# A change to a kernel

A Trainium2 kernel in raw Bass. Each change is traced through the code before it is run; then its result is given, and at the end why.

## The inputs

From the reference program:

~~~python
kernel_name = 'mk_adaln_d1_jaxref_r8_c516b9'
~~~

The reference program's inputs, by name, type and shape:

~~~text
L0_attn_x: float32 [2, 512, 256]
L0_attn_in_proj_w: float32 [1288, 256]
L0_attn_conv_w: float32 [768, 1, 4]
L0_attn_conv_b: float32 [768]
L0_attn_A_log: float32 [8]
L0_attn_D: float32 [8]
L0_attn_dt_bias: float32 [8]
L0_attn_norm_w: float32 [512]
L0_attn_out_proj_w: float32 [256, 512]
L0_ffn_Wg: float32 [256, 8]
L0_ffn_W1: float32 [8, 256, 352]
L0_ffn_W3: float32 [8, 256, 352]
L0_ffn_W2: float32 [8, 352, 256]
L0_ffn_sw1: float32 [256, 352]
L0_ffn_sw3: float32 [256, 352]
L0_ffn_sw2: float32 [352, 256]
L0_c: float32 [2, 256]
L0_wmod: float32 [256, 1536]
~~~

## The kernel

This version passes the check below. Parts that the changes do not touch are left out, as marked.

~~~python
from contextlib import ExitStack
import concourse.bass as bass
from concourse import mybir
P = 128
D = 256
KD = D // P
NB = 2
L = 512
NT = NB * L // P
TB = L // P
DI = 512
MD = DI // P
NH = 8
HD = DI // NH
NS = 128
Q = 64
NQ = P // Q
TAPS = 4
MC = MD + 2
DPROJ = 2 * DI + 2 * NS + NH
NE = 8
EB = 4
CAP = NB * L // NE
HID = 352
JH = 3
HJ = [0, P, HID - P]
DUP = HJ[1] + P - HJ[2]
EPS = 1e-5
C_CW = 0
C_CB = C_CW + MC * TAPS
C_NW = C_CB + MC
C_D = C_NW + MD
C_AL = C_D + MD
C_DB = C_AL + NH
C_C = C_DB + NH
C_WG = C_C + KD * NB
NPACK = C_WG + KD * NE
SA, CA, GA, SB, CB, GB = range(6)
def build(nc, x, in_w, out_w, pack, wmod, w1, w3, w2, sw1, sw3, sw2, out):
    f32, bf16, i32 = mybir.dt.float32, mybir.dt.bfloat16, mybir.dt.int32
    ALU, ACT, AX = mybir.AluOpType, mybir.ActivationFunctionType, mybir.AxisListType
    mod_rows = nc.dram_tensor("mod_rows", (6 * NB * KD, P), f32, kind="Internal").ap()
    xd = nc.dram_tensor("xd", (NE * CAP + NB * L, D), f32, kind="Internal").ap()
    oe = nc.dram_tensor("oe", (NE * CAP, D), f32, kind="Internal").ap()
    with ExitStack() as ctx:
        def sb(name, shape, dt=f32):
            return ctx.enter_context(nc.sbuf_tensor(name, shape, dt))
        def sem(name):
            return ctx.enter_context(nc.semaphore(name))
        ident = sb("ident", [P, P])
        ones = sb("ones", [P, P])
        le = sb("le", [P, Q])
        le2 = sb("le2", [P, P])
        gt2 = sb("gt2", [P, P])
        half = sb("half", [P, NQ, P])
        le_b = sb("le_b", [P, P], bf16)
        ones_b = sb("ones_b", [P, P], bf16)
# ... lines 58 to 74 left out
        sc = sb("sc", [P, KD * NB])
        mcol = sb("mcol", [P, 6 * NB * KD])
        msgn = sb("msgn", [P, 2, NB * KD])
        mabs = sb("mabs", [P, 2, NB * KD])
        mrow_sb = sb("mrow_sb", [6 * NB * KD, P])
        mrow = sb("mrow", [P, 4, NB, D])
        wog = sb("wog", [P, NB, MD, D])
# ... lines 82 to 94 left out
        acc = sb("acc", [P, 3, L])
        xcT = sb("xcT", [P, MC, NB * L])
        zs = sb("zs", [P, MD, NB * L])
        NDT = NT * NH
# ... lines 99 to 152 left out
        bank = [ctx.enter_context(nc.psum_tensor(f"bank{i}", [P, 512], f32))[:, :] for i in range(8)]
        SEG, XY, BG, YD, YOFF, MISC = 0, 2, 3, 4, 5, 7
        ST = [1, 6]
        proj_bank = [2, 3, 4, 5]
        mc_ps = bank[6][:, 0:24]
        mt_ps = bank[6][0:24, 128:256]
        dt_ps = bank[7][:, 0:NDT]
        out_ps = bank[MISC][:, 0:D]
# ... lines 161 to 171 left out
        s_pack, s_x = sem("pack_in"), [sem("x0_in"), sem("x1_in")]
        s_wma, s_wmb = sem("wmod_a_in"), sem("wmod_b_in")
        s_winx, s_winz = sem("winx_in"), sem("winz_in")
        s_wo, s_shw, s_sh2 = sem("wo_in"), sem("shared_up_in"), sem("shared_down_in")
        s_ew = [sem(f"expert{e}_in") for e in range(NE)]
        s_rowout, s_rowin = sem("mod_rows_out"), sem("mod_rows_in")
        s_zeroed, s_scat, s_xg = sem("xd_zeroed"), sem("scattered"), sem("slots_in")
        s_oeout, s_gath, s_out = sem("expert_out"), [sem(f"gathered{t}") for t in range(NT)], sem("stored")
        s_pc, s_const = sem("pool_chain"), sem("constants")
        s_rstd, s_expa, s_en = sem("rstd"), sem("exp_a"), sem("exp_neg")
        s_al, s_xdd, s_sdec, s_yg = sem("a_masked"), sem("x_decayed"), sem("state_decayed"), sem("y_gated")
        s_rr, s_rstd2, s_shg, s_pad = sem("rrms"), sem("rstd2"), sem("shared_gated"), sem("w2_pads")
        s_sc, s_hT, s_tap, s_xc, s_zs = sem("silu_c"), sem("hT"), sem("first_tap"), sem("conv_silu"), sem("z_silu")
        s_mrow, s_dec, s_l, s_btok = sem("mod_rows_sb"), sem("decays"), sem("decay_matrix"), sem("b_tokens")
        s_sq, s_h2T = sem("y_squared"), sem("h2T")
        s_sg, s_xdT, s_ex = sem("up_silu"), sem("slots_T"), sem("gate_exp")
        s_vc = sem("vector_chain")
        s_ve, s_xn, s_mcol, s_conv = sem("variance"), sem("x_normed"), sem("mod_cols"), sem("conv_done")
        s_nabs, s_dt, s_wog = sem("neg_abs"), sem("time_steps"), sem("wo_gated")
        s_m, s_xdt, s_gm = sem("m_matrix"), sem("x_dt"), sem("g_masked")
        s_yoffe, s_y, s_st = sem("yoff_scaled"), sem("y_sum"), sem("states")
        s_ydx, s_rv, s_x1, s_ve2, s_h2 = sem("y_plus_dx"), sem("mean_square"), sem("x1"), sem("variance2"), sem("h2_rows")
        s_sh, s_oh, s_dest, s_gate = sem("logits_shifted"), sem("one_hot"), sem("slots"), sem("gates")
        s_act, s_oes, s_fin = sem("up_act"), sem("expert_rows"), sem("final_rows")
        p_mc, p_mt, p_hT, p_dt, p_proj = sem("p_mod_cols"), sem("p_mod_rows"), sem("p_hT"), sem("p_dt"), sem("p_proj")
        p_small, p_xtok, p_bg, p_seg = sem("p_small"), sem("p_x_tokens"), sem("p_b_g"), sem("p_seg")
        p_yd, p_yoff, p_st, p_yT, p_out = sem("p_y_diag"), sem("p_y_off"), sem("p_state"), sem("p_yT"), sem("p_out")
        p_h2T, p_lg, p_pos = sem("p_h2T"), sem("p_logits"), sem("p_positions")
        p_up, p_xdT, p_dn, p_sd = sem("p_up"), sem("p_slots_T"), sem("p_down"), sem("p_shared_down")
        block = ctx.enter_context(nc.Block())
        def tok(c):
            return slice(c * P, (c + 1) * P)
        def seq(b):
            return slice(b * L, (b + 1) * L)
        def decays_before(c, q):
            return NQ * c + q + 1 - (c // TB + 1)
        UPS = [("shared", b, j) for b in range(NB) for j in range(JH)] + [("expert", e, 0) for e in range(NE)]
        NSH = NB * JH
        @block.sync
        def _(sp):
            sp.dma_start(pk[:, :], pack).then_inc(s_pack, 16)
            xv = x.rearrange("b (t p) d -> p (b t) d", p=P)
            wmv = wmod.rearrange("(k p) n -> p k n", p=P)
            wiv = in_w.rearrange("(k p) n -> p k n", p=P)
            sp.dma_start(xs[:, 0:TB, :], xv[:, 0:TB, :]).then_inc(s_x[0], 16)
            sp.dma_start(wm[:, :, 0:2 * D], wmv[:, :, 0:2 * D]).then_inc(s_wma, 16)
            sp.dma_start(win[:, :, DI:DPROJ], wiv[:, :, DI:DPROJ]).then_inc(s_winx, 16)
            sp.dma_start(xs[:, TB:NT, :], xv[:, TB:NT, :]).then_inc(s_x[1], 16)
            sp.dma_start(wm[:, :, 2 * D:6 * D], wmv[:, :, 2 * D:6 * D]).then_inc(s_wmb, 16)
            sp.dma_start(win[:, :, 0:DI], wiv[:, :, 0:DI]).then_inc(s_winz, 16)
            sp.dma_start(wo[:, :, :], out_w.rearrange("(m p) n -> p m n", p=P)).then_inc(s_wo, 16)
            sp.wait_ge(s_mrow, 1)
            sp.dma_start(mod_rows, mrow_sb[:, :]).then_inc(s_rowout, 16)
            sp.dma_start(shw1[:, :, :], sw1.rearrange("(k p) n -> p k n", p=P)).then_inc(s_shw, 16)
            sp.dma_start(shw3[:, :, :], sw3.rearrange("(k p) n -> p k n", p=P)).then_inc(s_shw, 16)
            sp.wait_ge(s_rowout, 16)
            sp.dma_start(mrow[:, :, :, :].rearrange("p a b d -> p (a b d)"),
                         mod_rows[GA * NB * KD:6 * NB * KD, :].rearrange("r n -> (r n)")
                         .partition_broadcast(P)).then_inc(s_rowin, 16)
            sp.dma_start(shw2[:, 0:2, :], sw2[0:2 * P, :].rearrange("(j p) n -> p j n", p=P)).then_inc(s_sh2, 16)
            sp.dma_start(shw2[DUP:P, 2, :], sw2[2 * P:HID, :]).then_inc(s_sh2, 16)
            sp.wait_ge(s_const, 1)
            for e in range(NE):
                sp.dma_start(xd[e * CAP:(e + 1) * CAP, :], zero[:, :]).then_inc(s_zeroed, 16)
            sp.wait_ge(s_pad, 1)
            def load_expert(e):
                q = e % EB
                if e >= EB:
                    sp.wait_ge(p_dn, e - EB + 1)
                sp.dma_start(ew1[:, q, :, :], w1[e].rearrange("(k p) n -> p k n", p=P)).then_inc(s_ew[e], 16)
                sp.dma_start(ew3[:, q, :, :], w3[e].rearrange("(k p) n -> p k n", p=P)).then_inc(s_ew[e], 16)
                sp.dma_start(ew2[:, q, 0:2, :], w2[e, 0:2 * P, :].rearrange("(j p) n -> p j n", p=P)).then_inc(s_ew[e], 16)
                sp.dma_start(ew2[DUP:P, q, 2, :], w2[e, 2 * P:HID, :]).then_inc(s_ew[e], 16)
# ... lines 245 to 262 left out
        def _(pool):
            chained = [0]
            def then_wait(ins):
                chained[0] += 1
                ins.then_inc(s_pc, 1)
                pool.wait_ge(s_pc, chained[0])
# ... lines 269 to 272 left out
            pool.memset(ones[:, :], 1.0)
            pool.memset(half[:, :, :], 1.0)
            then_wait(pool.memset(ident[:, :], 0.0))
            pool.affine_select(out=ident[:, :], in_=ident[:, :], compare_op=ALU.not_equal, fill=1.0,
                               base=0, pattern=[[-1, P]], channel_multiplier=1)
            pool.affine_select(out=le_b[:, :], in_=ones[:, :], compare_op=ALU.is_ge, fill=0.0,
# ... lines 279 to 283 left out
            pool.affine_select(out=gt2v, in_=onev, compare_op=ALU.is_gt, fill=0.0, base=0,
                               pattern=[[-Q, NQ], [-1, Q]], channel_multiplier=1)
            then_wait(pool.affine_select(out=half[:, :, :], in_=half[:, :, :], compare_op=ALU.is_ge, fill=0.0,
                                         base=0, pattern=[[-Q, NQ], [0, P]], channel_multiplier=1))
            pool.affine_select(out=gt2v, in_=gt2v, compare_op=ALU.is_ge, fill=0.0, base=Q - 1,
                               pattern=[[Q, NQ], [0, Q]], channel_multiplier=-1)
            pool.affine_select(out=half[:, :, :], in_=half[:, :, :], compare_op=ALU.is_ge, fill=0.0, base=Q - 1,
                               pattern=[[Q, NQ], [0, P]], channel_multiplier=-1)
            then_wait(pool.affine_select(out=le2v, in_=le2v, compare_op=ALU.is_ge, fill=0.0, base=0,
# ... lines 293 to 310 left out
            def masked_a(c):
                if c >= 2:
                    pool.wait_ge(p_seg, c - 1)
                pool.tensor_tensor(al[:, c % 2, :, :], le[:, :].unsqueeze(1).to_broadcast([P, NH, Q]),
                                   a[:, c, :].unsqueeze(2).to_broadcast([P, NH, Q]), ALU.mult).then_inc(s_al, 1)
            def rest_decay(c):
                pool.wait_ge(s_xdt, c + 1)
                pool.wait_ge(s_dec, c // TB + 1)
                if c >= 2:
                    pool.wait_ge(p_st, NQ * (c - 1))
                pool.tensor_tensor(xdd[:, c % 2, :].rearrange("p (h d) -> p h d", h=NH),
                                   xdt[:, c % 2, :].rearrange("p (h d) -> p h d", h=NH),
                                   dec[:, c // TB, 1, c % TB, :].unsqueeze(2).to_broadcast([P, NH, HD]),
                                   ALU.mult).then_inc(s_xdd, 1)
            def decayed_state(c, q):
                if c % TB == 0 and q == 0:
                    return
                pool.wait_ge(s_st, NQ * c + q)
                before = st[:, c % 2, 0, :] if q else st[:, (c - 1) % 2, NQ - 1, :]
                pool.tensor_tensor(stdec[:, q, :].rearrange("p (h d) -> p h d", h=NH),
                                   before.rearrange("p (h d) -> p h d", h=NH),
                                   dec[:, c // TB, 2 + q, c % TB, :].unsqueeze(2).to_broadcast([P, NH, HD]),
                                   ALU.mult).then_inc(s_sdec, 1)
            def gated(c):
                pool.wait_ge(s_ydx, c + 1)
                pool.wait_ge(s_zs, MD * (c // TB + 1))
                if c >= 2:
                    pool.wait_ge(p_out, c - 1)
                pool.tensor_tensor(yg[:, c % 2, :, :], ydx[:, c % 2, :, :], zs[:, :, tok(c)], ALU.mult).then_inc(s_yg, 1)
# ... lines 340 to 352 left out
            def rrms(c):
                pool.wait_ge(s_rv, c + 1)
                pool.tensor_tensor(rr[:, c:c + 1], rv[:, c:c + 1], neg_half[:, 0:1], ALU.pow).then_inc(s_rr, 1)
            def norm2(c):
                pool.wait_ge(s_ve2, c + 1)
                pool.tensor_tensor(rstd2[:, c:c + 1], ve2[:, c:c + 1], neg_half[:, 0:1], ALU.pow).then_inc(s_rstd2, 1)
            def scatter(b):
                pool.wait_ge(s_dest, b + 1)
                pool.wait_ge(s_zeroed, 16 * NE)
                for t in range(b * TB, (b + 1) * TB):
                    pool.indirect_dma_start(out=xd, out_offset=bass.IndirectOffsetOnAxis(ap=dest[:, t:t + 1], axis=0),
                                            in_=h2[:, t, :], in_offset=None).then_inc(s_scat, 16)
            for c in range(NT + 3):
                if c + 1 < NT:
                    rest_decay(c + 1)
                    decayed_state(c + 1, 0)
                if c + 2 < NT:
                    masked_a(c + 2)
                if 0 <= c - 2 < NT:
                    rrms(c - 2)
                if c + 1 < NT:
                    decayed_state(c + 1, 1)
                if 0 <= c - 1 < NT:
                    gated(c - 1)
                if 0 <= c - 2 < NT:
                    norm2(c - 2)
                if c == NT + 1:
                    scatter(0)
            scatter(1)
            pool.wait_ge(s_oeout, 16 * NE)
            for t in range(NT):
                pool.indirect_dma_start(out=gath[:, t, :], out_offset=None, in_=oe,
                                        in_offset=bass.IndirectOffsetOnAxis(ap=src[:, t:t + 1], axis=0)).then_inc(s_gath[t], 16)
        @block.scalar
        def _(act):
            act.wait_ge(s_pack, 16)
            act.activation(sc[:, :], pk[:, C_C:C_C + KD * NB], ACT.Silu).then_inc(s_sc, 1)
            act.wait_ge(s_mcol, 1)
            def hT_out(b):
                for k in range(KD):
                    act.wait_ge(p_hT, KD * b + k + 1)
                    act.activation(hT[:, k, seq(b)], bank[k], ACT.Identity,
                                   bias=mcol[:, (SA * NB + b) * KD + k:(SA * NB + b) * KD + k + 1],
                                   scale=mcol[:, (CA * NB + b) * KD + k:(CA * NB + b) * KD + k + 1]).then_inc(s_hT, 1)
            def first_tap(b, m):
                n, i = b * (MC + MD) + m, b * MC + m
                act.wait_ge(p_proj, n + 1)
                if i >= 3:
                    act.wait_ge(s_xc, i - 2)
                act.activation(acc[:, i % 3, :], bank[proj_bank[n % 4]], ACT.Identity,
                               bias=pk[:, C_CB + m:C_CB + m + 1],
                               scale=pk[:, C_CW + m * TAPS + TAPS - 1:C_CW + m * TAPS + TAPS]).then_inc(s_tap, 1)
            def conv_silu(b, m):
                i = b * MC + m
                act.wait_ge(s_conv, i + 1)
                act.activation(xcT[:, m, seq(b)], acc[:, i % 3, :], ACT.Silu).then_inc(s_xc, 1)
            def z_silu(b, m):
                n = b * (MC + MD) + MC + m
                act.wait_ge(p_proj, n + 1)
                act.activation(zs[:, m, seq(b)], bank[proj_bank[n % 4]], ACT.Silu).then_inc(s_zs, 1)
            hT_out(0)
            for b in range(NB):
                first_tap(b, 0)
                first_tap(b, 1)
                if b == 0:
                    hT_out(1)
                for m in range(2, MC):
                    conv_silu(b, m - 2)
                    first_tap(b, m)
                if b == 0:
                    act.wait_ge(p_mt, 1)
                    act.activation(mrow_sb[:, :], mt_ps, ACT.Copy).then_inc(s_mrow, 1)
                conv_silu(b, MC - 2)
                z_silu(b, 0)
                conv_silu(b, MC - 1)
                for m in range(1, MD):
                    z_silu(b, m)
            def decays(b):
                act.wait_ge(p_small, b + 1)
                act.activation(dec[:, b, :, :, :].rearrange("p q t h -> p (q t h)"), small_ps, ACT.Exp).then_inc(s_dec, 1)
            def decay_matrix(c):
                act.wait_ge(p_seg, c + 1)
                if c >= 2:
                    act.wait_ge(p_yd, c - 1)
                act.activation(lm[:, c % 2, :, :].rearrange("p h l -> p (h l)"),
                               bank[SEG], ACT.Exp).then_inc(s_l, 1)
            def b_tokens(c):
                act.wait_ge(p_bg, c + 1)
                if c >= 2:
                    act.wait_ge(p_st, NQ * (c - 1))
                act.activation(btok[:, c % 2, :], b_ps, ACT.Copy).then_inc(s_btok, 1)
            decays(0)
            b_tokens(0)
            decay_matrix(0)
            for c in range(NT + 4):
                if c + 1 < NT:
                    if (c + 1) % TB == 0:
                        decays((c + 1) // TB)
                    b_tokens(c + 1)
                    decay_matrix(c + 1)
                if 0 <= c - 1 < NT:
                    act.wait_ge(s_yg, c)
                    if c - 1 >= 2:
                        act.wait_ge(p_out, c - 2)
                    act.activation(sq[:, (c - 1) % 2, :, :].rearrange("p m n -> p (m n)"),
                                   yg[:, (c - 1) % 2, :, :].rearrange("p m n -> p (m n)"), ACT.Square).then_inc(s_sq, 1)
                if 0 <= c - 3 < NT:
                    t = c - 3
                    act.wait_ge(p_h2T, t + 1)
                    act.activation(h2T[:, :, tok(t)], h2T_ps.rearrange("p (k n) -> p k n", k=KD), ACT.Copy).then_inc(s_h2T, 1)
            def up_silu(u):
                kind, e, j = UPS[u]
                act.wait_ge(p_up, u + 1)
                if u >= 2:
                    act.wait_ge(s_act, u - 1)
                n = L if kind == "shared" else JH * P
                act.activation(sg[:, u % 2, 0:n], bank[up_bank[u % 2][0]][:, 0:n], ACT.Silu).then_inc(s_sg, 1)
            def slots_T(e):
                act.wait_ge(p_xdT, e + 1)
                if e >= 2:
                    act.wait_ge(p_up, NSH + e - 1)
                act.activation(xdT[:, e % 2, :, :].rearrange("p k n -> p (k n)"),
                               bank[xdT_bank[e % 2]][:, 0:KD * P], ACT.Copy).then_inc(s_xdT, 1)
            for u in range(NSH):
                up_silu(u)
            slots_T(0)
            for e in range(NE):
                if e + 1 < NE:
                    slots_T(e + 1)
                up_silu(NSH + e)
            act.wait_ge(s_sh, NB)
            act.activation(ex[:, :, :].rearrange("p t e -> p (t e)"), sh[:, :, :].rearrange("p t e -> p (t e)"),
                           ACT.Exp).then_inc(s_ex, 1)
        @block.vector
        def _(dve):
            vec = nc.vector
            chained = [0]
            def then_wait(ins):
                chained[0] += 1
                ins.then_inc(s_vc, 1)
                dve.wait_ge(s_vc, chained[0])
            def norm1(b):
                dve.wait_ge(s_x[b], 16)
                for t in range(b * TB, (b + 1) * TB):
                    then_wait(vec.bn_stats(stats[:, :], xs[:, t, :]))
                    then_wait(vec.bn_aggr(mv[:, t, :], stats[:, :]))
                bt = slice(b * TB, (b + 1) * TB)
                vec.tensor_scalar(ve[:, bt], mv[:, bt, 1], EPS, None, ALU.add).then_inc(s_ve, 1)
                dve.wait_ge(s_rstd, b + 1)
                for t in range(b * TB, (b + 1) * TB):
                    vec.tensor_scalar(xn[:, t, :], xs[:, t, :], mv[:, t, 0:1], rstd[:, t:t + 1],
                                      ALU.subtract, ALU.mult).then_inc(s_xn, 1)
            norm1(0)
            for half in range(2):
                dve.wait_ge(p_mc, half + 1)
                n = 2 if half == 0 else 4
                q0 = 0 if half == 0 else 2
                then_wait(vec.tensor_copy(
                    mcol[:, q0 * 4:(q0 + n) * 4].rearrange("p (q b k) -> p q b k", b=NB, k=KD),
                    mc_ps[:, q0 * 4:(q0 + n) * 4].rearrange("p (q k b) -> p q b k", b=NB, k=KD)))
                if half == 0:
                    vec.tensor_scalar(mcol[:, CA * 4:CA * 4 + 4], mcol[:, CA * 4:CA * 4 + 4], 1.0, None,
                                      ALU.add).then_inc(s_mcol, 1)
                    norm1(1)
                else:
                    gates = mcol[:, :].rearrange("p (u r c) -> p u r c", u=2, r=3)[:, :, 2, :]
                    vec.tensor_scalar(mcol[:, CB * 4:CB * 4 + 4], mcol[:, CB * 4:CB * 4 + 4], 1.0, None, ALU.add)
                    then_wait(vec.tensor_scalar(msgn[:, :, :], gates, 0.0, 2.0, ALU.is_ge, ALU.mult))
                    vec.tensor_scalar(msgn[:, :, :], msgn[:, :, :], -1.0, None, ALU.add)
                    then_wait(vec.scalar_tensor_tensor(mabs[:, :, :], gates, -1.0, gates, ALU.mult, ALU.max))
                    vec.scalar_tensor_tensor(gates, mabs[:, :, :], 0.25, msgn[:, :, :],
                                             ALU.max, ALU.mult).then_inc(s_mcol, 1)
            def conv(b, m):
                n, i = b * (MC + MD) + m, b * MC + m
                dve.wait_ge(s_tap, i + 1)
                ps = bank[proj_bank[n % 4]]
                for s in range(1, TAPS):
                    w = C_CW + m * TAPS + TAPS - 1 - s
                    ins = vec.scalar_tensor_tensor(acc[:, i % 3, s:L], ps[:, 0:L - s], pk[:, w:w + 1],
                                                   acc[:, i % 3, s:L], ALU.mult, ALU.add)
                    if s < TAPS - 1:
                        then_wait(ins)
                ins.then_inc(s_conv, 1)
            for m in range(MC):
                conv(0, m)
            dve.wait_ge(p_dt, 1)
            then_wait(vec.tensor_tensor(v[:, :].rearrange("p (t h) -> p t h", h=NH),
                                        dt_ps.rearrange("p (t h) -> p t h", h=NH),
                                        pk[:, C_DB:C_DB + NH].unsqueeze(1).to_broadcast([P, NT, NH]), ALU.add))
            vec.scalar_tensor_tensor(nabs[:, :], v[:, :], -1.0, v[:, :], ALU.mult, ALU.min).then_inc(s_nabs, 1)
            dve.wait_ge(s_en, 1)
            then_wait(vec.tensor_scalar(zz[:, :], en[:, :], 2.0, None, ALU.add))
            then_wait(vec.reciprocal(zz[:, :], zz[:, :]))
            then_wait(vec.tensor_tensor(zz[:, :], zz[:, :], en[:, :], ALU.mult))
            then_wait(vec.tensor_tensor(z2[:, :], zz[:, :], zz[:, :], ALU.mult))
            then_wait(vec.tensor_scalar(pp[:, :], z2[:, :], 1.0 / 17, None, ALU.mult))
            for k in (15, 13, 11, 9, 7, 5, 3):
                then_wait(vec.scalar_tensor_tensor(pp[:, :], pp[:, :], 1.0 / k, z2[:, :], ALU.add, ALU.mult))
            then_wait(vec.scalar_tensor_tensor(pp[:, :], pp[:, :], 1.0, zz[:, :], ALU.add, ALU.mult))
            then_wait(vec.tensor_scalar(v[:, :], v[:, :], 0.0, None, ALU.max))
            dtf = dt[:, :, :].rearrange("p t h -> p (t h)")
            then_wait(vec.scalar_tensor_tensor(dtf, pp[:, :], 2.0, v[:, :], ALU.mult, ALU.add))
            dve.wait_ge(s_expa, 1)
            vec.scalar_tensor_tensor(a[:, :, :], dt[:, :, :], -1.0, expa[:, :].unsqueeze(1).to_broadcast([P, NT, NH]),
                                     ALU.mult, ALU.mult).then_inc(s_dt, 1)
            for m in range(MC):
                conv(1, m)
            dve.wait_ge(s_rowin, 16)
            dve.wait_ge(s_wo, 16)
            for b in range(NB):
                for m in range(MD):
                    vec.scalar_tensor_tensor(wog[:, b, m, :], wo[:, m, :], pk[:, C_NW + m:C_NW + m + 1],
                                             mrow[:, 0, b, :], ALU.mult, ALU.mult).then_inc(s_wog, 1)
            def x_dt(c):
                dve.wait_ge(p_xtok, c + 1)
                if c >= 2:
                    dve.wait_ge(p_yd, c - 1)
                    dve.wait_ge(s_xdd, c - 1)
                vec.tensor_tensor(xdt[:, c % 2, :].rearrange("p (h d) -> p h d", h=NH),
                                  bank[XY].rearrange("p (h d) -> p h d", h=NH),
                                  dt[:, c, :].unsqueeze(2).to_broadcast([P, NH, HD]), ALU.mult).then_inc(s_xdt, 1)
            def g_masked(c):
                dve.wait_ge(s_btok, c + 1)
                vec.tensor_tensor(gm[:, c % 2, :], g_ps, le[:, :], ALU.mult).then_inc(s_gm, 1)
            def m_matrix(c):
                dve.wait_ge(s_l, c + 1)
                dve.wait_ge(s_gm, c + 1)
                vec.tensor_tensor(lm[:, c % 2, :, :], lm[:, c % 2, :, :],
                                  gm[:, c % 2, :].unsqueeze(1).to_broadcast([P, NH, Q]), ALU.mult).then_inc(s_m, 1)
            def y_sum(c):
                dve.wait_ge(p_yoff, c + 1)
                dve.wait_ge(s_dec, c // TB + 1)
                vec.tensor_tensor(yoff.rearrange("p (h d) -> p h d", h=NH),
                                  bank[YOFF].rearrange("p (h d) -> p h d", h=NH),
                                  dec[:, c // TB, 0, c % TB, :].unsqueeze(2).to_broadcast([P, NH, HD]),
                                  ALU.mult).then_inc(s_yoffe, 1)
                dve.wait_ge(s_yoffe, c + 1)
                dve.wait_ge(p_yd, c + 1)
                if c >= 2:
                    dve.wait_ge(p_yT, c - 1)
                vec.tensor_tensor(y[:, c % 2, :], yoff, bank[YD], ALU.add).then_inc(s_y, 1)
            def state(c, q):
                dve.wait_ge(p_st, NQ * c + q + 1)
                if c >= 2:
                    dve.wait_ge(p_yoff, c - 1)
                if c % TB == 0 and q == 0:
                    vec.tensor_copy(st[:, c % 2, q, :], bank[ST[q]]).then_inc(s_st, 1)
                    return
                dve.wait_ge(s_sdec, decays_before(c, q))
                vec.tensor_tensor(st[:, c % 2, q, :], stdec[:, q, :], bank[ST[q]], ALU.add).then_inc(s_st, 1)
            def y_plus_dx(c):
                dve.wait_ge(p_yT, c + 1)
                if c >= 2:
                    dve.wait_ge(s_yg, c - 1)
                for m in range(MD):
                    ins = vec.scalar_tensor_tensor(ydx[:, c % 2, m, :], xcT[:, m, tok(c)], pk[:, C_D + m:C_D + m + 1],
                                                   bank[XY][:, m * P:(m + 1) * P], ALU.mult, ALU.add)
                ins.then_inc(s_ydx, 1)
            def mean_square(t):
                dve.wait_ge(p_out, t + 1)
                vec.tensor_scalar(rv[:, t:t + 1], ssq_ps[:, t:t + 1], 1.0 / DI, EPS, ALU.mult, ALU.add).then_inc(s_rv, 1)
# ... lines 614 to 627 left out
            def route(b):
# ... lines 629 to 638 left out
                for t in range(b * TB, (b + 1) * TB):
                    if t == 0:
                        ins = vec.memset(pre[:, 0, :], 0.0)
                    else:
                        ins = vec.tensor_tensor(pre[:, t, :], pre[:, t - 1, :], oh[:, t - 1, :], ALU.add)
                    if t % TB < TB - 1:
# ... lines 645 to 648 left out
            def slots(b):
                ts = slice(b * TB, (b + 1) * TB)
                dve.wait_ge(p_pos, b + 1)
                then_wait(vec.tensor_tensor(cnts[:, ts, :], pos_ps.rearrange("p (t e) -> p t e", e=NE)[:, ts, :],
                                            oh[:, ts, :], ALU.mult))
                then_wait(vec.tensor_reduce(cnt[:, ts], cnts[:, ts, :], AX.X, ALU.add))
                vec.tensor_scalar(keep[:, ts], cnt[:, ts], float(CAP), None, ALU.is_le)
                then_wait(vec.tensor_tensor(flat[:, ts], cnt[:, ts], off[:, ts], ALU.add))
                then_wait(vec.tensor_tensor(dlt[:, ts], flat[:, ts], spill[:, ts], ALU.subtract))
                then_wait(vec.tensor_tensor(dlt[:, ts], dlt[:, ts], keep[:, ts], ALU.mult))
                vec.tensor_tensor(src[:, ts], flat[:, ts], keep[:, ts], ALU.mult)
                vec.tensor_tensor(dest[:, ts], dlt[:, ts], spill[:, ts], ALU.add).then_inc(s_dest, 1)
# ... lines 661 to 687 left out
            def up_act(u):
                kind, e, j = UPS[u]
                dve.wait_ge(s_sg, u + 1)
                g, w = bank[up_bank[u % 2][1]], sg[:, u % 2, :]
                if kind == "shared":
                    vec.tensor_tensor(shact[:, j, seq(e)], w, g, ALU.mult).then_inc(s_act, 1)
                else:
                    if e >= 2:
                        dve.wait_ge(p_dn, e - 1)
                    vec.tensor_tensor(eact[:, e % 2, :, :].rearrange("p j n -> p (j n)"), w[:, 0:JH * P],
                                      g[:, 0:JH * P], ALU.mult).then_inc(s_act, 1)
# ... lines 699 to 702 left out
            for e in range(NE + 1):
                if e < NE:
                    up_act(NSH + e)
                if e >= 1:
                    dve.wait_ge(p_dn, e)
                    vec.tensor_copy(oes[:, e - 1, :], bank[down_bank[(e - 1) % 2]][:, 0:D]).then_inc(s_oes, 1)
            dve.wait_ge(s_ex, 1)
            then_wait(vec.tensor_reduce(es[:, :], ex[:, :, :], AX.X, ALU.add))
            then_wait(vec.reciprocal(gate[:, :], es[:, :]))
            then_wait(vec.tensor_tensor(gate[:, :], gate[:, :], keep[:, :], ALU.mult))
            for t in range(NT):
                dve.wait_ge(s_gath[t], 16)
                then_wait(vec.scalar_tensor_tensor(res[:, t, :], gath[:, t, :], gate[:, t:t + 1],
                                                   mrow[:, GB - GA, t // TB, :], ALU.mult, ALU.mult))
                then_wait(vec.tensor_tensor(res[:, t, :], res[:, t, :], xs[:, t, :], ALU.add))
                dve.wait_ge(p_sd, t + 1)
                vec.tensor_tensor(res[:, t, :], res[:, t, :], bank[sd_bank[t % 4]][:, 0:D], ALU.add).then_inc(s_fin, 1)
        @block.tensor
        def _(pe):
            mm = pe.matmul
            pe.wait_ge(s_sc, 1)
            def mod_cols(lo, hi):
                for j in range(lo, hi):
                    for k in range(KD):
                        ins = mm(mc_ps[:, j * NB:(j + 1) * NB], wm[:, k, j * P:(j + 1) * P], sc[:, k * NB:(k + 1) * NB],
                                 start=(k == 0), stop=(k == KD - 1))
                ins.then_inc(p_mc, 1)
            def transposed_x(b):
                pe.wait_ge(s_xn, TB * (b + 1))
                for k in range(KD):
                    if b:
                        pe.wait_ge(s_hT, k + 1)
                    for i in range(TB):
                        ins = pe.transpose(bank[k][:, i * P:(i + 1) * P], xn[:, b * TB + i, k * P:(k + 1) * P], ident[:, :])
                    ins.then_inc(p_hT, 1)
            def project(b, q):
                n = b * (MC + MD) + q
                col = DI + q * P if q < MC else (q - MC) * P
                if n >= 4:
                    b4, q4 = divmod(n - 4, MC + MD)
                    if q4 < MC:
                        pe.wait_ge(s_conv, b4 * MC + q4 + 1)
                    else:
                        pe.wait_ge(s_zs, b4 * MD + q4 - MC + 1)
                for k in range(KD):
                    ins = mm(bank[proj_bank[n % 4]], win[:, k, col:col + P], hT[:, k, seq(b)],
                             start=(k == 0), stop=(k == KD - 1))
                ins.then_inc(p_proj, 1)
            pe.wait_ge(s_wma, 16)
            mod_cols(0, 2 * KD)
            pe.wait_ge(s_const, 1)
            transposed_x(0)
            pe.wait_ge(s_hT, KD)
            pe.wait_ge(s_winx, 16)
            project(0, 0)
            project(0, 1)
            transposed_x(1)
            project(0, 2)
            pe.wait_ge(s_wmb, 16)
            pe.wait_ge(s_mcol, 1)
            mod_cols(2 * KD, 6 * KD)
            project(0, 3)
            pe.wait_ge(s_mcol, 2)
            pe.transpose(mt_ps, mcol[:, :], ident[:, :]).then_inc(p_mt, 1)
            project(0, 4)
            pe.wait_ge(s_hT, NB * KD)
            for t in range(NT):
                for k in range(KD):
                    ins = mm(dt_ps[:, t * NH:(t + 1) * NH], hT[:, k, tok(t)], win[:, k, DPROJ - NH:DPROJ],
                             start=(k == 0), stop=(k == KD - 1))
            ins.then_inc(p_dt, 1)
            project(0, 5)
            pe.wait_ge(s_winz, 16)
            for q in range(MC, MC + MD):
                project(0, q)
            for q in range(MC + MD):
                project(1, q)
            def small(b):
                if b == 0:
                    pe.wait_ge(s_dt, 1)
                    pe.wait_ge(s_mrow, 1)
                else:
                    pe.wait_ge(s_st, NQ * (TB - 1) + 1)
                n = TB * NH
                rhs = a[:, b * TB:(b + 1) * TB, :].rearrange("p t h -> p (t h)")
                for q, lhs in enumerate((le2[:, :], gt2[:, :], half[:, 0, :], half[:, 1, :])):
                    ins = mm(small_ps[:, q * n:(q + 1) * n], lhs, rhs, start=True, stop=True)
                ins.then_inc(p_small, 1)
            def prep(c):
                b = c // TB
                pe.wait_ge(s_xc, MC * (b + 1))
                if c == 0:
                    pe.wait_ge(s_conv, NB * MC)
                    pe.wait_ge(s_zs, NB * MD)
                if c >= 1:
                    pe.wait_ge(s_xdt, c)
                if c >= 3:
                    pe.wait_ge(s_ydx, c - 2)
                for m in range(MD):
                    ins = pe.transpose(bank[XY][:, m * P:(m + 1) * P], xcT[:, m, tok(c)], ident[:, :])
                ins.then_inc(p_xtok, 1)
                if c >= 1:
                    pe.wait_ge(s_gm, c)
                if c >= 5:
                    pe.wait_ge(s_h2T, c - 4)
                pe.transpose(b_ps, xcT[:, MD, tok(c)], ident[:, :])
                for q in range(NQ):
                    cols = slice(c * P + q * Q, c * P + (q + 1) * Q)
                    ins = mm(g_ps[q * Q:(q + 1) * Q, :], xcT[:, MD, cols], xcT[:, MD + 1, cols], start=True, stop=True)
                ins.then_inc(p_bg, 1)
                pe.wait_ge(s_al, c + 1)
                if c >= 1:
                    pe.wait_ge(s_l, c)
                mm(bank[SEG], gt2[:, :], al[:, c % 2, :, :].rearrange("p h l -> p (h l)"),
                   start=True, stop=True).then_inc(p_seg, 1)
            def state_sums(c):
                pe.wait_ge(s_dec, c // TB + 1)
                pe.wait_ge(s_btok, c + 1)
                pe.wait_ge(s_xdd, c + 1)
                for q in range(NQ):
                    rows = slice(q * Q, (q + 1) * Q)
                    if c >= 1:
                        pe.wait_ge(s_st, NQ * (c - 1) + q + 1)
                    mm(bank[ST[q]], btok[rows, c % 2, :], xdd[rows, c % 2, :], start=True, stop=True).then_inc(p_st, 1)
            def scan(c):
                if c >= 1:
                    pe.wait_ge(s_y, c)
                for q in range(NQ):
                    rows = slice(q * Q, (q + 1) * Q)
# ... lines 832 to 842 left out
            def y_transposed(c):
                pe.wait_ge(s_y, c + 1)
                pe.wait_ge(s_xdt, min(c + 3, NT))
                if c >= 1:
                    pe.wait_ge(s_ydx, c)
                for m in range(MD):
                    ins = pe.transpose(bank[XY][:, m * P:(m + 1) * P], y[:, c % 2, m * P:(m + 1) * P], ident[:, :])
                ins.then_inc(p_yT, 1)
            def out_project(c):
                b = c // TB
                if c == 0:
                    pe.wait_ge(s_wog, NB * MD)
                else:
                    pe.wait_ge(s_x1, c)
                pe.wait_ge(s_yg, c + 1)
# ... lines 858 to 863 left out
            def h2_transposed(t):
                pe.wait_ge(s_h2, t + 1)
                pe.wait_ge(s_gm, min(t + 5, NT))
                if t >= 1:
                    pe.wait_ge(s_h2T, t)
                for k in range(KD):
                    ins = pe.transpose(h2T_ps[:, k * P:(k + 1) * P], h2[:, t, k * P:(k + 1) * P], ident[:, :])
                ins.then_inc(p_h2T, 1)
            def logits(t):
                pe.wait_ge(s_h2T, t + 1)
                pe.wait_ge(s_x1, min(t + 2, NT))
                if t == TB:
                    pe.wait_ge(s_oh, 1)
                elif t == TB + 1:
                    pe.wait_ge(s_dest, 1)
                for k in range(KD):
                    ins = mm(lg_ps[:, t * NE:(t + 1) * NE], h2T[:, k, tok(t)], pk[:, C_WG + k * NE:C_WG + (k + 1) * NE],
                             start=(k == 0), stop=(k == KD - 1))
                ins.then_inc(p_lg, 1)
            def positions(b):
                pe.wait_ge(s_oh, b + 1)
                pe.wait_ge(s_x1, NT - 1 + b)
                n = TB * NE
                ps = pos_ps[:, b * n:(b + 1) * n]
                ts = slice(b * TB, (b + 1) * TB)
                mm(ps, le_b[:, :], oh[:, ts, :].rearrange("p t e -> p (t e)"), start=True, stop=False)
                mm(ps, ones_b[:, :], pre[:, ts, :].rearrange("p t e -> p (t e)"), start=False, stop=True).then_inc(p_pos, 1)
# ... lines 891 to 905 left out
            def slots_transposed(e):
                pe.wait_ge(s_xg, 16 * (e // 4 + 1))
                if e == 1:
                    pe.wait_ge(s_dest, NB)
                if e >= 2:
                    pe.wait_ge(s_xdT, e - 1)
                for k in range(KD):
                    ins = pe.transpose(bank[xdT_bank[e % 2]][:, k * P:(k + 1) * P],
                                       xg[:, e, k * P:(k + 1) * P], ident[:, :])
                ins.then_inc(p_xdT, 1)
            def up_expert(e):
                u = NSH + e
                pe.wait_ge(s_ew[e], 64)
                pe.wait_ge(s_xdT, e + 1)
                pe.wait_ge(s_act, u - 1)
                for q, w in enumerate((ew1, ew3)):
                    for j in range(JH):
                        for k in range(KD):
                            ins = mm(bank[up_bank[u % 2][q]][:, j * P:(j + 1) * P], w[:, e % EB, k, HJ[j]:HJ[j] + P],
                                     xdT[:, e % 2, k, :], start=(k == 0), stop=(k == KD - 1))
                ins.then_inc(p_up, 1)
            def down_expert(e):
                pe.wait_ge(s_act, NSH + e + 1)
                pe.wait_ge(s_pad, 1)
                if e >= 2:
                    pe.wait_ge(s_oes, e - 1)
                for j in range(JH):
                    ins = mm(bank[down_bank[e % 2]][:, 0:D], eact[:, e % 2, j, :], ew2[:, e % EB, j, :],
                             start=(j == 0), stop=(j == JH - 1))
                ins.then_inc(p_dn, 1)
            def down_shared(t):
                pe.wait_ge(s_shg, NB)
                pe.wait_ge(s_act, len(UPS))
                if t >= 4:
                    pe.wait_ge(s_fin, t - 3)
                for j in range(JH):
                    ins = mm(bank[sd_bank[t % 4]][:, 0:D], shact[:, j, tok(t)], shw2g[:, t // TB, j, :],
                             start=(j == 0), stop=(j == JH - 1))
                ins.then_inc(p_sd, 1)
# ... lines 945 to 979 left out
def kernel(L0_attn_x, L0_attn_in_proj_w, L0_attn_conv_w, L0_attn_conv_b, L0_attn_A_log, L0_attn_D,
# ... lines 981 to 985 left out
    def blocks(m):
        m = np.asarray(m)
        m = m.reshape(-1, P, int(np.prod(m.shape[1:])) if m.ndim > 1 else 1)
        return m.transpose(1, 0, 2).reshape(P, -1)
    pack = np.concatenate([
        blocks(L0_attn_conv_w), blocks(L0_attn_conv_b), blocks(L0_attn_norm_w),
# ... lines 992 to 1001 left out
    for name, value in ins.items():
        value = np.ascontiguousarray(value)
        arrays[f"in_{name}"] = value
        aps[name] = nc.dram_tensor(f"in_{name}", value.shape, mybir.dt.from_np(value.dtype), kind="ExternalInput").ap()
    aps["out"] = nc.dram_tensor("out_x", (NB, L, D), mybir.dt.float32, kind="ExternalOutput").ap()
    build(nc, **aps)
    return run_bass_kernel_spmd(nc, [arrays], core_ids=[0]).results[0]["out_x"]
~~~

## The check

Each version is built for the chip and then run in the instruction-level simulator with its race detector on. The run must end, and the outputs must be finite and agree with the reference within bounds. A version can fail by a data race, a semaphore race, a deadlock, NaN or inf, wrong values, a read of memory that it has not written, or a refusal by the build. The simulator fills memory that was never written with NaN and refuses most reads of bytes that still belong to an earlier tile. The race detector takes semaphore waits and drains, with what follows from them, as order. Queue order serves between TensorE's matmuls and transposes, except in the row-tile case below; on another engine it does not order a compute instruction's write after an earlier compute instruction's read, whatever the distance. It also counts as data races, when nothing orders them, two engines on one PSUM bank and 32-partition quadrant, reads included; two matmuls from different row tiles of one tiling mode into one bank and quadrant; and two Pool instructions in which different Q7 cores both read or both write the same 16 partitions, the cores being counted from each operand's start partition. A wait on an engine's compute instruction covers its earlier compute instructions. Most reads of SBUF or PSUM bytes last written under another tensor's name are refused, padding included.

## Change 1, to the kernel above

~~~diff
--- before.py
+++ after.py
@@ -205,6 +205,10 @@
             return slice(b * L, (b + 1) * L)
         def decays_before(c, q):
             return NQ * c + q + 1 - (c // TB + 1)
+        PROJ = [0, 1, MC, 2, MC + 1, 3, MC + 2, 4, MC + 3, 5]
+        NPROJ = MC + MD
+        def place(b, q):
+            return b * NPROJ + PROJ.index(q)
         UPS = [("shared", b, j) for b in range(NB) for j in range(JH)] + [("expert", e, 0) for e in range(NE)]
         NSH = NB * JH
         @block.sync
@@ -395,38 +399,38 @@
                                    bias=mcol[:, (SA * NB + b) * KD + k:(SA * NB + b) * KD + k + 1],
                                    scale=mcol[:, (CA * NB + b) * KD + k:(CA * NB + b) * KD + k + 1]).then_inc(s_hT, 1)
             def first_tap(b, m):
-                n, i = b * (MC + MD) + m, b * MC + m
+                n, i = place(b, m), b * MC + m
                 act.wait_ge(p_proj, n + 1)
                 if i >= 3:
                     act.wait_ge(s_xc, i - 2)
                 act.activation(acc[:, i % 3, :], bank[proj_bank[n % 4]], ACT.Identity,
                                bias=pk[:, C_CB + m:C_CB + m + 1],
                                scale=pk[:, C_CW + m * TAPS + TAPS - 1:C_CW + m * TAPS + TAPS]).then_inc(s_tap, 1)
-            def conv_silu(b, m):
-                i = b * MC + m
+            def conv_silu(i):
+                b, m = divmod(i, MC)
                 act.wait_ge(s_conv, i + 1)
                 act.activation(xcT[:, m, seq(b)], acc[:, i % 3, :], ACT.Silu).then_inc(s_xc, 1)
             def z_silu(b, m):
-                n = b * (MC + MD) + MC + m
+                n = place(b, MC + m)
                 act.wait_ge(p_proj, n + 1)
                 act.activation(zs[:, m, seq(b)], bank[proj_bank[n % 4]], ACT.Silu).then_inc(s_zs, 1)
             hT_out(0)
             for b in range(NB):
-                first_tap(b, 0)
-                first_tap(b, 1)
-                if b == 0:
-                    hT_out(1)
-                for m in range(2, MC):
-                    conv_silu(b, m - 2)
-                    first_tap(b, m)
-                if b == 0:
-                    act.wait_ge(p_mt, 1)
-                    act.activation(mrow_sb[:, :], mt_ps, ACT.Copy).then_inc(s_mrow, 1)
-                conv_silu(b, MC - 2)
-                z_silu(b, 0)
-                conv_silu(b, MC - 1)
-                for m in range(1, MD):
-                    z_silu(b, m)
+                for q in PROJ:
+                    i = b * MC + q
+                    if q >= MC:
+                        z_silu(b, q - MC)
+                        continue
+                    if i >= 2:
+                        conv_silu(i - 2)
+                    first_tap(b, q)
+                    if i == 1:
+                        hT_out(1)
+                    if i == 4:
+                        act.wait_ge(p_mt, 1)
+                        act.activation(mrow_sb[:, :], mt_ps, ACT.Copy).then_inc(s_mrow, 1)
+            conv_silu(NB * MC - 2)
+            conv_silu(NB * MC - 1)
             def decays(b):
                 act.wait_ge(p_small, b + 1)
                 act.activation(dec[:, b, :, :, :].rearrange("p q t h -> p (q t h)"), small_ps, ACT.Exp).then_inc(s_dec, 1)
@@ -523,7 +527,7 @@
                     vec.scalar_tensor_tensor(gates, mabs[:, :, :], 0.25, msgn[:, :, :],
                                              ALU.max, ALU.mult).then_inc(s_mcol, 1)
             def conv(b, m):
-                n, i = b * (MC + MD) + m, b * MC + m
+                n, i = place(b, m), b * MC + m
                 dve.wait_ge(s_tap, i + 1)
                 ps = bank[proj_bank[n % 4]]
                 for s in range(1, TAPS):
@@ -533,13 +537,16 @@
                     if s < TAPS - 1:
                         then_wait(ins)
                 ins.then_inc(s_conv, 1)
-            for m in range(MC):
+            for m in range(MC - 1):
                 conv(0, m)
             dve.wait_ge(p_dt, 1)
             then_wait(vec.tensor_tensor(v[:, :].rearrange("p (t h) -> p t h", h=NH),
                                         dt_ps.rearrange("p (t h) -> p t h", h=NH),
                                         pk[:, C_DB:C_DB + NH].unsqueeze(1).to_broadcast([P, NT, NH]), ALU.add))
             vec.scalar_tensor_tensor(nabs[:, :], v[:, :], -1.0, v[:, :], ALU.mult, ALU.min).then_inc(s_nabs, 1)
+            conv(0, MC - 1)
+            for m in range(2):
+                conv(1, m)
             dve.wait_ge(s_en, 1)
             then_wait(vec.tensor_scalar(zz[:, :], en[:, :], 2.0, None, ALU.add))
             then_wait(vec.reciprocal(zz[:, :], zz[:, :]))
@@ -555,7 +562,7 @@
             dve.wait_ge(s_expa, 1)
             vec.scalar_tensor_tensor(a[:, :, :], dt[:, :, :], -1.0, expa[:, :].unsqueeze(1).to_broadcast([P, NT, NH]),
                                      ALU.mult, ALU.mult).then_inc(s_dt, 1)
-            for m in range(MC):
+            for m in range(2, 4):
                 conv(1, m)
             dve.wait_ge(s_rowin, 16)
             dve.wait_ge(s_wo, 16)
@@ -563,6 +570,8 @@
                 for m in range(MD):
                     vec.scalar_tensor_tensor(wog[:, b, m, :], wo[:, m, :], pk[:, C_NW + m:C_NW + m + 1],
                                              mrow[:, 0, b, :], ALU.mult, ALU.mult).then_inc(s_wog, 1)
+            for m in range(4, MC):
+                conv(1, m)
             def x_dt(c):
                 dve.wait_ge(p_xtok, c + 1)
                 if c >= 2:
@@ -735,15 +744,17 @@
                     for i in range(TB):
                         ins = pe.transpose(bank[k][:, i * P:(i + 1) * P], xn[:, b * TB + i, k * P:(k + 1) * P], ident[:, :])
                     ins.then_inc(p_hT, 1)
+            def wait_read(n):
+                b, i = divmod(n, NPROJ)
+                if PROJ[i] < MC:
+                    pe.wait_ge(s_conv, b * MC + PROJ[i] + 1)
+                else:
+                    pe.wait_ge(s_zs, b * MD + PROJ[i] - MC + 1)
             def project(b, q):
-                n = b * (MC + MD) + q
+                n = place(b, q)
                 col = DI + q * P if q < MC else (q - MC) * P
                 if n >= 4:
-                    b4, q4 = divmod(n - 4, MC + MD)
-                    if q4 < MC:
-                        pe.wait_ge(s_conv, b4 * MC + q4 + 1)
-                    else:
-                        pe.wait_ge(s_zs, b4 * MD + q4 - MC + 1)
+                    wait_read(n - 4)
                 for k in range(KD):
                     ins = mm(bank[proj_bank[n % 4]], win[:, k, col:col + P], hT[:, k, seq(b)],
                              start=(k == 0), stop=(k == KD - 1))
@@ -754,29 +765,28 @@
             transposed_x(0)
             pe.wait_ge(s_hT, KD)
             pe.wait_ge(s_winx, 16)
-            project(0, 0)
-            project(0, 1)
+            project(0, PROJ[0])
+            project(0, PROJ[1])
             transposed_x(1)
-            project(0, 2)
-            pe.wait_ge(s_wmb, 16)
-            pe.wait_ge(s_mcol, 1)
-            mod_cols(2 * KD, 6 * KD)
-            project(0, 3)
-            pe.wait_ge(s_mcol, 2)
-            pe.transpose(mt_ps, mcol[:, :], ident[:, :]).then_inc(p_mt, 1)
-            project(0, 4)
+            pe.wait_ge(s_winz, 16)
+            project(0, PROJ[2])
+            project(0, PROJ[3])
             pe.wait_ge(s_hT, NB * KD)
             for t in range(NT):
                 for k in range(KD):
                     ins = mm(dt_ps[:, t * NH:(t + 1) * NH], hT[:, k, tok(t)], win[:, k, DPROJ - NH:DPROJ],
                              start=(k == 0), stop=(k == KD - 1))
             ins.then_inc(p_dt, 1)
-            project(0, 5)
-            pe.wait_ge(s_winz, 16)
-            for q in range(MC, MC + MD):
-                project(0, q)
-            for q in range(MC + MD):
-                project(1, q)
+            project(0, PROJ[4])
+            pe.wait_ge(s_wmb, 16)
+            pe.wait_ge(s_mcol, 1)
+            mod_cols(2 * KD, 6 * KD)
+            project(0, PROJ[5])
+            pe.wait_ge(s_mcol, 2)
+            pe.transpose(mt_ps, mcol[:, :], ident[:, :]).then_inc(p_mt, 1)
+            for b in range(NB):
+                for q in PROJ[6 if b == 0 else 0:]:
+                    project(b, q)
             def small(b):
                 if b == 0:
                     pe.wait_ge(s_dt, 1)
@@ -792,8 +802,8 @@
                 b = c // TB
                 pe.wait_ge(s_xc, MC * (b + 1))
                 if c == 0:
-                    pe.wait_ge(s_conv, NB * MC)
-                    pe.wait_ge(s_zs, NB * MD)
+                    for n in range(NB * NPROJ - 4, NB * NPROJ):
+                        wait_read(n)
                 if c >= 1:
                     pe.wait_ge(s_xdt, c)
                 if c >= 3:
~~~

### Trace

1. Hunks in order, with MD = 4, MC = 6, KD = 2, TB = 4, NT = 8.
- Helpers: `PROJ` = [0, 1, 6, 2, 7, 3, 8, 4, 9, 5], `NPROJ` = 10, `place(b, q)` gives the projection's ordinal n. Touches bank choice `proj_bank[n % 4]` and `p_proj` thresholds.
- Scalar: `first_tap`, `z_silu` use `place`; `conv_silu` takes a flat i; the loop follows `PROJ`. Touches `acc`, `xcT`, `zs`, `mrow_sb`, `s_tap`, `s_xc`, `s_zs`, `s_hT`, `s_mrow`.
- Vector: `conv` uses `place`; the convs are split around the time-step work and the `wog` loop. Touches `s_conv`, `s_nabs`, `s_dt`, `s_wog`.
- Tensor: `wait_read`; reordered start, with `mod_cols(2 * KD, 6 * KD)` and `mt_ps` later; waits on `s_winz`, `s_wmb`, `s_mcol` moved.
- `prep(0)`: two waits replaced by four `wait_read` calls.

2. Ordinals and banks. `place(0, ·)` gives q0→0, q1→1, q6→2, q2→3, q7→4, q3→5, q8→6, q4→7, q9→8, q5→9. `proj_bank` = [2, 3, 4, 5], so n = 0..3 use banks 2, 3, 4, 5 and n = 4 uses bank 2 again. For b = 1, n runs 10..19. The PE issue order is `PROJ[0]`..`PROJ[9]` then the second batch from 0, so n is also the issue count and `act.wait_ge(p_proj, n + 1)` names the right matmul. That mapping is sound.

3. Does `wait_read(n - 4)` name the reader of the reused bank? For n = 4, `divmod(0, 10)` gives b = 0, `PROJ[0]` = 0 < 6, so the wait is `s_conv >= 1`. For n = 6, `PROJ[2]` = 6, so `s_zs >= 1`. For n = 13, n - 4 = 9, `PROJ[9]` = 5, so `s_conv >= 6`. For n = 19, n - 4 = 15, i = 5, q = 3, so `s_conv >= 10`. The conv waited on follows its `first_tap` through `s_tap`, so both readers of the bank are covered. As bank protection the thresholds fit.

4. Weights for the early z projection. `project(0, 6)` takes columns 0:128 of `win`, written by the DMA that increments `s_winz`. The line `pe.wait_ge(s_winz, 16)` precedes it, and that DMA sits in the sync queue before `sp.wait_ge(s_mrow, 1)`, so it does not depend on later work. Columns from DI on, with the dt columns, are under `s_winx`. The inputs of these matmuls are covered.

5. PE stream up to the first reuse, with its requirements:
- `mod_cols(0, 4)` raises `p_mc` to 1.
- `transposed_x(0)` needs `s_xn >= 4`, from `norm1(0)`.
- n = 0, n = 1: no bank wait.
- `transposed_x(1)` needs `s_xn >= 8` from `norm1(1)`, and `s_hT` 1 and 2.
- n = 2, n = 3: no bank wait.
- `pe.wait_ge(s_hT, NB * KD)`, that is 4, then the dt matmuls, `p_dt` = 1.
- `project(0, PROJ[4])`, n = 4: `wait_read(0)`, so `pe.wait_ge(s_conv, 1)`.
- Only then `pe.wait_ge(s_wmb, 16)`, `pe.wait_ge(s_mcol, 1)`, `mod_cols(2 * KD, 6 * KD)`, whose `ins.then_inc(p_mc, 1)` makes `p_mc` 2.

6. Can the vector engine deliver `s_conv` = 1 at that moment? Its stream begins `norm1(0)`, then `for half in range(2): dve.wait_ge(p_mc, half + 1)`. At half = 0 it waits for `p_mc >= 1`, copies the first columns, raises `s_mcol` to 1, and runs `norm1(1)`. At half = 1 it waits for `p_mc >= 2`. The convs come after the loop: `for m in range(MC - 1): conv(0, m)`. The change moves no conv ahead of the loop, and `s_conv` is incremented only by `ins.then_inc(s_conv, 1)` inside `conv` in the printed lines.

So the vector queue stands at `p_mc >= 2`, and the PE stands at `s_conv >= 1` in front of the matmuls that raise `p_mc` to 2. The printed increments of `p_mc` are only those of `mod_cols`. Each queue runs its stream in order, so neither can pass.

7. Is it a cycle on every schedule? The values are fixed: `p_mc` is 1 and `s_conv` is 0 when both reach these waits, whatever the DMA timing. In the old order n = 0, 1, 2 came before `mod_cols` and n = 3 after it; the first reuse, n = 4, followed the second `p_mc` increment. The new order puts one projection too many in front. Four banks give four projections without a read, and this is the fifth.

8. Where do the other engines stand? Scalar: `hT_out(0)`, `first_tap(0, 0)`, `first_tap(0, 1)`, `hT_out(1)`, then `z_silu(0, 0)` with `p_proj >= 3`, then `conv_silu(0)`, which waits `s_conv >= 1` and stops. Sync stops at `s_mrow >= 1`, which follows `p_mt`, which the PE issues later still. Nothing outside the pair can release it.

9. Does a race come before the stop? `hT_out(1)` reads banks 0 and 1 after `p_hT` 3 and 4, and the PE rewrites each only after `s_hT`. First taps read banks 2 and 3 after `p_proj`; no conv has run there. `z_silu(0, 0)` reads bank 4 after `p_proj` = 3. The dt matmuls write bank 7 with no printed reader yet. The vector copy of `mc_ps` reads bank 6, and `mod_cols` comes back to that bank only after `s_mcol`. No unordered pair shows in this stretch.

10. Remaining places, briefly. `acc[i % 3]`: `first_tap` at i waits `s_xc >= i - 2`, and `conv_silu(i - 2)` precedes it in the queue, so the slot's last reader, i - 3, is done. `prep(0)` waits on n = 16..19: `s_zs` 7, `s_conv` 11, `s_zs` 8, `s_conv` 12, so the last values match the removed `NB * MC` and `NB * MD`. The producers of `s_en` and `s_expa` lie in lines left out; they do not bear on the stop.

11. The ordinals, thresholds and weights hold, and no earlier race is found. The forecast is a certain deadlock: the PE waits at n = 4 for `s_conv >= 1`, while the vector engine waits for `p_mc >= 2`, which the PE issues behind that wait. The run would stop with no engine able to advance.

Verdict before the run: it deadlocks (chance of passing: 2 in 100).

### Result

The version deadlocked.

~~~text
DeadlockException: Deadlock detected!
simulate(): machine quiescent with 32 timeline(s) still parked — deadlock:
  core 0 I-1387: parked on SemWait { wait: SyncWait { sync_type: semaphore, id: 164, ant_name: Some("conv_done"), wait_mode: sem_ge_imm, wait_value: Some(1), wait_reg: None }, receive_overhead_ns: 29 }
  core 0 I-185: parked on SemWait { wait: SyncWait { sync_type: semaphore, id: 165, ant_name: Some("neg_abs"), wait_mode: sem_ge_imm, wait_value: Some(1), wait_reg: None }, receive_overhead_ns: 35 }
  core 0 I-402: parked on SemWait { wait: SyncWait { sync_type: semaphore, id: 164, ant_name: Some("conv_done"), wait_mode: sem_ge_imm, wait_value: Some(1), wait_reg: None }, receive_overhead_ns: 8 }
[cut]
~~~

## Trying a fix

Step 6 found this: both printed `conv_done` waits for 1 match `wait_read(0)` and `conv_silu(0)`; the `neg_abs` wait for 1 is also downstream. The message is cut before any `p_mod_cols` wait. The repair must issue the second `mod_cols` before `project(0, PROJ[4])`.

~~~diff
--- before.py
+++ after.py
@@ -778,8 +778,8 @@
                              start=(k == 0), stop=(k == KD - 1))
             ins.then_inc(p_dt, 1)
-            project(0, PROJ[4])
             pe.wait_ge(s_wmb, 16)
             pe.wait_ge(s_mcol, 1)
             mod_cols(2 * KD, 6 * KD)
+            project(0, PROJ[4])
             project(0, PROJ[5])
             pe.wait_ge(s_mcol, 2)
~~~

With `p_mc` at 2 before the first bank reuse, the vector engine leaves its `half` loop and reaches `conv(0, 0)`, whose tap needs only n = 0. `s_wmb` and `s_mcol` need nothing later. Projection order and thresholds stay the same; bank 6 is still guarded by `s_mcol`. The remaining risk is a later stall or race that the deadlock hid, most likely around the left-out producers of `s_en` and `s_expa`; the printed waits show none. Chance of passing: 88 in 100.

The patched version passed the check.

The pass confirms the cycle as the fault and shows no second one behind it; the patched version was not run on a chip. The patch cures it and gives up the place of n = 4 ahead of `mod_cols(2 * KD, 6 * KD)`. "The repair must issue the second `mod_cols`" first is too strong: by the printed lines, the `p_mc >= 2` wait in the vector queue, with the work of `half` = 1 that follows it, could move behind `conv(0, 0)` instead.

## Why change 1 failed

The deciding rule: a queue runs in order, so a wait can be met only if its increment does not itself need something that stands behind the wait. It comes from the code, and the Trainium skill's page on debugging hangs lists unsatisfiable semaphore waits as a cause of hangs: a chip would hang too (not run). Before the change, the second `mod_cols` stood ahead of the first bank reuse, which protected these lines.

The trace in hindsight. Steps 5 and 6 decided it, and both hold: one has the PE half of the cycle, the other the vector half. The `p_mc` half rests on the code, since that wait is not among the printed lines of the message; the pass of the patched version bears it out. The recounts hold: the order of `PROJ`, the banks, and the thresholds 7, 11, 8 and 12 for n = 16 to 19. The producers of `s_en` and `s_expa` were left out, as step 10 says, and the verdict did not use them; in the patched version they caused no stall. The printed lines show only that the vector engine's waits for `s_en` and `s_expa` stand behind its `half` loop. Step 9's claim of no earlier race fits the deadlock being the fault reported.

To carry over. When matmuls are reordered over a small ring of PSUM banks, take each one that waits for a bank's reader, and check that nothing the reader's engine must wait for first, directly or through other queues, is issued by the matmul engine behind that wait.
